# A change to a kernel

A Trainium2 kernel in raw Bass. Each change is traced through the code before it is run; then its result is given, and at the end why.

## The inputs

The reference program's inputs, by name, type and shape:

~~~text
L0_attn_x: float32 [2, 1024, 256]
L0_attn_W_in: float32 [1344, 256]
L0_attn_conv_w: float32 [768, 4]
L0_attn_dt_bias: float32 [64]
L0_attn_A_log: float32 [64]
L0_attn_D: float32 [64]
L0_attn_norm_w: float32 [512]
L0_attn_W_out: float32 [256, 512]
L0_ffn_w_gate: float32 [256, 8]
L0_ffn_w_gate_up: float32 [8, 256, 256]
L0_ffn_w_down: float32 [8, 128, 256]
L0_ffn_w_sh_gate_up: float32 [256, 1024]
L0_ffn_w_sh_down: float32 [512, 256]
L1_attn_w_qkv: float32 [768, 256]
L1_attn_b_qkv: float32 [768]
L1_attn_w_out: float32 [256, 256]
L1_attn_b_out: float32 [256]
L1_ffn_w1: float32 [1024, 256]
L1_ffn_b1: float32 [1024]
L1_ffn_w2: float32 [256, 1024]
L1_ffn_b2: float32 [256]
L2_attn_ln_scale: float32 [256]
L2_attn_ln_bias: float32 [256]
L2_attn_mix_k: float32 [256]
L2_attn_mix_v: float32 [256]
L2_attn_mix_r: float32 [256]
L2_attn_time_first: float32 [256]
L2_attn_time_decay: float32 [256]
L2_attn_Wk: float32 [256, 256]
L2_attn_Wv: float32 [256, 256]
L2_attn_Wr: float32 [256, 256]
L2_attn_Wo: float32 [256, 256]
L2_ffn_wq_gate: int32 [704, 256]
L2_ffn_s_gate: float32 [704]
L2_ffn_wq_up: int32 [704, 256]
L2_ffn_s_up: float32 [704]
L2_ffn_wq_down: int32 [256, 704]
L2_ffn_s_down: float32 [256]
L3_attn_ln1_g: float32 [256]
L3_attn_ln1_b: float32 [256]
L3_attn_ln2_g: float32 [256]
L3_attn_ln2_b: float32 [256]
L3_attn_tm_g: float32 [256]
L3_attn_tm_b: float32 [256]
L3_attn_time_decay: float32 [256]
L3_attn_time_first: float32 [256]
L3_attn_Wk: float32 [256, 256]
L3_attn_Wv: float32 [256, 256]
L3_attn_Wr: float32 [256, 256]
L3_attn_Wo: float32 [256, 256]
L3_attn_bo: float32 [256]
L3_attn_cm_g: float32 [256]
L3_attn_cm_b: float32 [256]
L3_attn_Wck: float32 [256, 1024]
L3_attn_Wcv: float32 [1024, 256]
L3_attn_Wcr: float32 [256, 256]
L3_ffn_router_weight: float32 [8, 256]
L3_ffn_router_bias: float32 [8]
L3_ffn_gate_up_proj: float32 [8, 256, 512]
L3_ffn_gate_up_proj_bias: float32 [8, 512]
L3_ffn_down_proj: float32 [8, 256, 256]
L3_ffn_down_proj_bias: float32 [8, 256]
~~~

## The kernel

This version passes the check below. Parts that the changes do not touch are left out, as marked.

~~~python
from contextlib import ExitStack
import concourse.bass as bass
from concourse import mybir
from concourse.alu_op_type import AluOpType as ALU
F32 = mybir.dt.float32
BF16 = mybir.dt.bfloat16
I32 = mybir.dt.int32
U32 = mybir.dt.uint32
ACT = mybir.ActivationFunctionType
AX = mybir.AxisListType
P = 128
BATCH, SEQ, DIM = 2, 1024, 256
TOKENS = BATCH * SEQ
TILES = TOKENS // P
GROUP = 512
GT = GROUP // P
HALVES = SEQ // GROUP
DK = DIM // P
HID, HEADS, HEAD_P, STATE, CONV_K = 512, 64, 8, 128, 4
# ... lines 20 to 22 left out
N_EXP = 8
# ... lines 24 to 47 left out
class Event:
    def __init__(self, sem, per, credit=0, base=0):
        self.sem, self.per, self.credit, self.base = sem, per, credit, base
    def grant(self, eng):
        eng.sem_inc(self.sem, self.credit)
    def done(self, trip, n=None):
        n = self.per - 1 if n is None else n
        return self.base + self.credit + trip * self.per + n + 1
    def room(self, trip, n=0):
        return self.base + trip * self.per + n + 1
# ... lines 58 to 63 left out
    def wait_filled(self, eng, trip, n):
        eng.wait_ge(self.filled.sem, self.filled.done(trip, n))
def spread(ap, axis, n):
    wide = ap.unsqueeze(axis)
    shape = list(wide.shape)
    shape[axis] = n
    return wide.broadcast_to(shape)
def layer0(nc, mem, ctx, io):
    sb, ps, sem = mem.scoped(ctx, "l0")
    BLK = 32
    NB = P // BLK
    PIECES, PH = 4, HEADS // 4
    NCH = GT
# ... lines 77 to 79 left out
    col, row = mem.col, mem.l0_row
    w, l1, moe = mem.l0, mem.l1, mem.moe
    before = sb("before", [P, 1, P])
    after = sb("after", [P, P])
    lower = mem.lower
    exp_a = sb("exp_a", [P, HEADS])
    stats = sb("stats", [P, TILES, 6])
    moments = sb("moments", [P, TILES, 2])
    rstd = sb("rstd", [P, TILES])
    xa = mem.xa
    xnT = sb("xnT", [P, DK, GROUP])
# ... lines 91 to 114 left out
    turn = sb("turn", [P, NB, BLK])
# ... lines 116 to 119 left out
    lmax = sb("lmax", [P, TILES])
# ... lines 121 to 131 left out
    gt, eq = [flat[:, i * 1024:(i + 1) * 1024].rearrange("p (t e f) -> p t e f", t=TILES, e=N_EXP) for i in range(2)]
# ... lines 133 to 139 left out
    lg, rank, chosen, first = [t.rearrange("p (t e) -> p t e", e=N_EXP) for t in tables[0:4]]
    prior = tables[4]
    count, upto, restart = [t.rearrange("p (e t) -> p e t", e=N_EXP) for t in tables[5:8]]
    xn = xa[:, 0:GT, :]
# ... lines 144 to 148 left out
    hmT = [xa[:, 4, i * P:(i + 1) * P] for i in range(2)]
    oe = [xa[:, 14 + i, :] for i in range(2)]
# ... lines 151 to 158 stand in the diff
        steps_at.setdefault(place, []).append(f)
    def tile_jobs(f):
        back = (("tx", f), ("gu", f - 1), ("dn", f - 3), ("th", f - 2))
        return [(job, i) for job, i in back if 0 <= i < MOE_TILES]
    names = [("xT", 0, k) for k in range(DK)]
# ... lines 164 to 192 left out
    jobs = Jobs(mem, banks, 1, order)
    mem.filled_base[0] -= GROUPS * NCH
    moments_ready = Event(mem.moments_ready, GROUPS, base=0 * GROUPS)
    rstd_ready = Event(mem.rstd_ready, GROUPS, base=0 * GROUPS)
# ... lines 197 to 213 left out
    bc_landed = [sem(f"l0_bc_landed{k}") for k in range(PIECES)]
    dd_ready = Event(sem("l0_dd_ready"), NCH * PIECES)
# ... lines 216 to 220 left out
    e_ready = Event(sem("l0_e_ready"), NCH * PIECES)
    m_ready = Event(sem("l0_m_ready"), NCH * PIECES)
    strip_done = Event(sem("l0_strip_done"), NCH * PIECES, credit=PIECES)
# ... lines 224 to 235 left out
    ranked = Event(sem("l0_ranked"), 1)
# ... lines 237 to 251 left out
    def _(sp):
# ... lines 253 to 318 left out
    def _(pe):
        def mm(out, lhsT, rhs, start=True, stop=True, **kw):
            return nc.tensor.matmul(out, lhsT, rhs, start=start, stop=stop, **kw)
# ... lines 322 to 379 left out
                    last = nc.tensor.transpose(jobs.bank(("tx", f))[:, k * P:(k + 1) * P],
                                               xg[f % 3][:, k * P:(k + 1) * P], ident[:, :])
# ... lines 382 to 561 left out
    def _(act):
# ... lines 563 to 667 left out
        for g in range(GROUPS):
# ... lines 669 to 686 left out
            for c in range(NCH):
# ... lines 688 to 694 left out
                act.wait_ge(strip_done.sem, strip_done.done(g, (c + 1) * PIECES - 1))
# ... lines 696 to 698 left out
                nc.scalar.activation(yd[:, :, :].rearrange("p a i -> p (a i)"), jobs.bank(("near", g, c)),
                                     ACT.Copy).then_inc(yd_ready.sem, 1)
# ... lines 701 to 716 left out
    def _(pool):
# ... lines 718 to 759 left out
        for n in range(GROUPS):
            pool.wait_ge(moments_ready.sem, moments_ready.done(0, n))
            tiles = slice(n * GT, (n + 1) * GT)
            nc.gpsimd.tensor_tensor(rstd[:, tiles], moments[:, tiles, 1], mem.neg_half[:, tiles], ALU.pow).then_inc(
                rstd_ready.sem, 1)
# ... lines 765 to 769 left out
        def out_scale(g, c):
            pool.wait_ge(ssq_ready.sem, ssq_ready.done(g, c))
            nc.gpsimd.tensor_tensor(yr[:, 1:2], yr[:, 0:1], mem.neg_half[:, 0:1], ALU.pow).then_inc(
                yr_ready.sem, 1)
        def differences(g, c):
            for k in range(PIECES):
                heads = slice(k * PH, (k + 1) * PH)
                pool.wait_ge(bc_landed[k], 16 * NB * (g * NCH + c + 1))
                nc.gpsimd.tensor_tensor(bc[:, k, :, :], bc[:, k, :, :], spread(lc[:, c, heads], 1, BLK),
                                        ALU.subtract).then_inc(dd_ready.sem, 1)
# ... lines 780 to 798 left out
        def scatter(t):
            if t == 0:
                pool.wait_ge(moe.slots_ready, 1)
                pool.wait_ge(cleared, 16 * CLEARS)
            for i in range(TOP_K):
                nc.gpsimd.indirect_dma_start(slots_in, bass.IndirectOffsetOnAxis(slot_u[:, i, t:t + 1], 0),
# ... lines 805 to 830 stand in the diff
                    differences(g, c + 1)
# ... lines 832 to 849 stand in the diff
        def down_add(g, n):
# ... lines 851 to 855 left out
        def out_stats(g, c):
            jobs.wait_filled(dve, 0, ("out", g, c))
            nc.vector.tensor_scalar(yr[:, 0:1], jobs.bank(("out", g, c))[:, 256:257], 1.0 / HID, 1e-5, ALU.mult,
                                    ALU.add).then_inc(ssq_ready.sem, 1)
# ... lines 860 to 865 left out
        def measure(n):
            for t in range(n * GT, (n + 1) * GT):
                nc.vector.bn_stats(stats[:, t, :], x[:, t, :])
            dve.drain()
            for t in range(n * GT, (n + 1) * GT):
                nc.vector.bn_aggr(moments[:, t, :], stats[:, t, :])
            dve.drain()
            tiles = slice(n * GT, (n + 1) * GT)
            nc.vector.tensor_scalar(moments[:, tiles, 1], moments[:, tiles, 1], 1e-5, None, ALU.add).then_inc(
                moments_ready.sem, 1)
        def normalise(g, dst, again=0):
            dve.wait_ge(rstd_ready.sem, rstd_ready.done(again, g))
            for t in range(GT):
                at = g * GT + t
                last = nc.vector.tensor_scalar(dst[:, t, :], x[:, at, :], moments[:, at, 0:1], rstd[:, at:at + 1],
                                               ALU.subtract, ALU.mult)
            return last
        def turned(name, g, dst):
# ... lines 884 to 886 left out
        def side(g):
            tiles = slice(g * GT, (g + 1) * GT)
# ... lines 889 to 896 left out
        def route():
# ... lines 898 to 911 left out
            dve.drain().then_inc(ranked.sem, 1)
# ... lines 913 to 921 left out
        def dispatch():
# ... lines 923 to 1075 left out
        def add(t):
            dve.wait_ge(moe.fetched[t], 16 * TOP_K)
            for i in range(TOP_K):
                dve.drain()
                last = nc.vector.scalar_tensor_tensor(out=x[:, t, :], in0=got[TOP_K * t + i],
                                                      scalar=share[:, i, t:t + 1], in1=x[:, t, :],
                                                      op0=ALU.mult, op1=ALU.add)
            last.then_inc(added.sem, 1)
# ... lines 1084 to 1099 left out
        def take_folds():
            for name, part in (("w_qk", l1.w_qk), ("w_vo", l1.w_vo)):
                jobs.wait_filled(dve, 0, name)
                nc.vector.tensor_copy(part.rearrange("p k n -> p (k n)"), jobs.bank(name))
                jobs.free(dve.drain(), name)
# ... lines 1105 to 1119 left out
        normalise(0, xa).then_inc(xa_ready.sem, 1)
# ... lines 1121 to 1125 left out
        for n in range(1, GROUPS):
            normalise(n, xa[:, n * GT:(n + 1) * GT, :]).then_inc(xa_ready.sem, 1)
# ... lines 1128 to 1148 left out
        for g in range(GROUPS):
# ... lines 1150 to 1165 left out
            for c in range(NCH):
# ... lines 1167 to 1173 left out
                next_state(g, c)
                near(g, c, 1)
# ... lines 1176 to 1182 stand in the diff
                near(g, c, 2)
# ... lines 1184 to 1190 stand in the diff
                    take_xs(g, c + 1)
                elif g + 1 < GROUPS:
                    turned("xT", g + 1, xnT)
                near(g, c, 3)
# ... lines 1195 to 1201 stand in the diff
                    if g == 0:
                        dve.wait_ge(moe.scattered, 16 * TOP_K * TILES)
                    else:
                        jobs.wait_filled(dve, 0, ("xT", g, DK - 1))
                    normalise(g + 1, xn).then_inc(xn_ready.sem, 1)
# ... lines 1207 to 1228 stand in the diff
class Jobs:
# ... lines 1230 to 1244 left out
    def bank(self, job):
        return self.banks[:, self.place[job][0], :]
# ... lines 1247 to 1251 left out
    def wait_filled(self, eng, trip, job):
        b, n = self.place[job]
        eng.wait_ge(self.filled[b].sem, self.filled[b].done(trip, n))
    def free(self, last, job):
        last.then_inc(self.freed[self.place[job][0]].sem, 1)
# ... lines 1257 to 1259 left out
def layer1(nc, mem, ctx, io):
    sb, ps, sem = mem.scoped(ctx, "l1")
    x, ident, ones, col, row, w = mem.x, mem.ident, mem.ones, mem.col, mem.row, mem.l1
    stats = sb("stats", [P, TILES, 6])
    moments = sb("moments", [P, TILES, 2])
    rstd = sb("rstd", [P, TILES])
    xn = mem.xa[:, 0:GT, :]
    xnT = sb("xnT", [P, DK, SEQ])
# ... lines 1268 to 1297 left out
    jobs = Jobs(mem, banks, BATCH, order)
    moments_ready = Event(mem.moments_ready, TILES // GT, base=1 * (TILES // GT))
    rstd_ready = Event(mem.rstd_ready, TILES // GT, base=1 * (TILES // GT))
# ... lines 1301 to 1313 left out
    def _(sp):
        mem.load_l2(sp, io)
    @block.tensor
    def _(pe):
        def mm(out, lhsT, rhs, start=True, stop=True):
            return nc.tensor.matmul(out, lhsT, rhs, start=start, stop=stop)
# ... lines 1320 to 1326 left out
                        last = nc.tensor.transpose(jobs.bank(("xnT", hf, k))[:, t * P:(t + 1) * P],
                                                   xn[:, t, k * P:(k + 1) * P], ident[:, :])
# ... lines 1329 to 1393 left out
    def _(act):
        with act.Fori(0, BATCH) as b:
            for hf in range(HALVES):
                half = slice(hf * GROUP, (hf + 1) * GROUP)
                jobs.wait_filled(act, b, ("xnT", hf, 1))
                nc.scalar.activation(xnT[:, 1, half], jobs.bank(("xnT", hf, 1)), ACT.Copy).then_inc(xnT_act.sem, 1)
                jobs.free(act.drain(), ("xnT", hf, 1))
                for m in range(DK):
                    jobs.wait_filled(act, b, ("q", hf, m))
                    nc.scalar.activation(qT[:, m, half], jobs.bank(("q", hf, m)), ACT.Identity,
                                         bias=q_bias[:, m:m + 1]).then_inc(q_ready.sem, 1)
                    jobs.free(act.drain(), ("q", hf, m))
                for f in range(FFN_BLK):
                    jobs.wait_filled(act, b, ("f", hf, f))
                    nc.scalar.activation(hT[:, f, :], jobs.bank(("f", hf, f)), ACT.Gelu,
                                         bias=col("b1", f)).then_inc(h_ready.sem, 1)
                    jobs.free(act.drain(), ("f", hf, f))
            def turn(qt):
# ... lines 1412 to 1487 left out
                nc.vector.tensor_copy(xnT[:, 0, hf * GROUP:(hf + 1) * GROUP], jobs.bank(("xnT", hf, 0))).then_inc(xnT_dve.sem, 1)
# ... lines 1489 to 1544 left out
def layer2(nc, mem, ctx, io):
    sb, ps, sem = mem.scoped(ctx, "l2")
    x, ident, ones, col, row, w = mem.x, mem.ident, mem.ones, mem.col, mem.row, mem.l2
    groups = BATCH * HALVES
    stats = sb("stats", [P, TILES, 6])
    moments = sb("moments", [P, TILES, 2])
    rstd = sb("rstd", [P, TILES])
    moments2 = sb("moments2", [P, GT, 2])
    rstd2 = sb("rstd2", [P, GT])
    xn = sb("xn", [P, GT, DIM])
    xnT = sb("xnT", [P, DK, GROUP])
# ... lines 1556 to 1587 left out
    jobs = Jobs(mem, banks, 1, [(n, i % 8) for i, n in enumerate(names)])
    moments_ready = Event(mem.moments_ready, TILES // GT, base=2 * (TILES // GT))
    rstd_ready = Event(mem.rstd_ready, TILES // GT, base=2 * (TILES // GT))
# ... lines 1591 to 1611 left out
        def mm(out, lhsT, rhs, start=True, stop=True):
            return nc.tensor.matmul(out, lhsT, rhs, start=start, stop=stop)
# ... lines 1614 to 1692 left out
            nc.scalar.activation(xnT[:, 1, :], jobs.bank(("xnT", g, 1)), ACT.Copy).then_inc(xT_act.sem, 1)
# ... lines 1694 to 1740 left out
    def _(dve):
# ... lines 1742 to 1778 left out
            nc.vector.tensor_copy(xnT[:, 0, :], jobs.bank(("xnT", g, 0))).then_inc(xT_dve.sem, 1)
# ... lines 1780 to 1794 left out
        def add(name, g):
            if name == "down":
                dve.wait_ge(skip_added.sem, skip_added.done(g))
            for t in range(GT // 2):
                jobs.wait_filled(dve, 0, (name, g, t))
                xt = x[:, g * GT + 2 * t:g * GT + 2 * t + 2, :]
                last = nc.vector.tensor_tensor(xt, xt, jobs.bank((name, g, t)).rearrange(
                    "p (t d) -> p t d", t=2), ALU.add)
                jobs.free(last, (name, g, t))
            dve.drain()
        def mix(g, i, name):
# ... lines 1806 to 1927 left out
        last = groups - 1
# ... lines 1929 to 1937 left out
GROUPS = TOKENS // GROUP
# ... lines 1939 to 1955 left out
def layer3(nc, mem, ctx, io, out):
    sb, ps, sem = mem.scoped(ctx, "l3")
    x, ident, ones, col, row, w = mem.x, mem.ident, mem.ones, mem.col, mem.row, mem.l3
    stats = sb("stats", [P, GT, 6])
    moments = sb("moments", [P, GT, 2])
    rstd = sb("rstd", [P, GT])
    xn = mem.xa
    tmp = sb("tmp", [P, GT, DIM])
    xnT = sb("xnT", [P, DK, GROUP])
    xlT = sb("xlT", [P, DK, 1 + GROUP])
    mixT = sb("mixT", [P, DK, GROUP])
    dec = sb("dec", [P, DK, SEQ])
    junk = sb("junk", [P, GROUP])
    toT = sb("toT", [P, DK, GROUP])
# ... lines 1970 to 1978 stand in the diff
    keep = sb("keep", [P, DK])
    kcT = mem.region_c[:, 0:CM_BLK * GROUP].rearrange("p (a n) -> p a n", a=CM_BLK)
    rT = mem.region_c[:, CM_BLK * GROUP:CM_BLK * GROUP + DK * SEQ].rearrange("p (a n) -> p a n", a=DK)
    lg = sb("lg", [P, TILES, N_EXP])
    rank = sb("rank", [P, TILES, N_EXP])
    chosen = sb("chosen", [P, TILES, N_EXP])
    first = sb("first", [P, TILES, N_EXP])
# ... lines 1986 to 2012 left out
    PAIRS = len(got) // TOP_K
# ... lines 2014 to 2025 stand in the diff
              15: [("turn_l", 3)], 16: [("mix", 3)], 17: [("time_row", 1), ("scale", 2)], 18: [("turn", 2)],
              19: [("no", 2)], 21: [("nc", 2)], 23: [("turn_c", 2), ("scale", 3)], 25: [("turn", 3)],
              26: [("no", 3)], 28: [("nc", 3)]}
    for i in range(MOE_TILES + 2):
        PLAN += moe_slot(i) + beside.get(i, [])
    PLAN += [("fetch", t) for t in range(TILES)] + [("kc", 2)] + [("add", t) for t in range(2)]
# ... lines 2032 to 2034 left out
    for step, n in PLAN:
# ... lines 2036 to 2045 left out
        elif step in ("tx", "gu", "th", "dn"):
# ... lines 2047 to 2049 left out
        elif step == "turn":
            names += [("to", n, t) for t in range(GT // 2)]
        elif step == "turn_c":
            names += [("xc", n, k) for k in range(DK)]
        elif step == "kc":
            names += [("rc", n, t) for t in range(GT // 2)] + [("kc", n, f) for f in range(CM_BLK)]
# ... lines 2056 to 2062 stand in the diff
    rstd_ready = Event(mem.rstd_ready, len(norm_steps), base=3 * (TILES // GT))
    normed = [(step, n) for step, n in PLAN if step in ("nx", "nm", "nc")]
    normed_at = {step: i for i, step in enumerate(normed)}
# ... lines 2066 to 2073 stand in the diff
    consts_ready = sem("l3_consts_ready")
    owner_ready = sem("l3_owner_ready")
# ... lines 2076 to 2095 left out
    def _(sp):
# ... lines 2097 to 2109 left out
        for i in range(MOE_TILES + 2):
            if i + 3 < MOE_TILES:
                jobs.wait_filled(sp, 0, ("tx", i))
# ... lines 2113 to 2123 left out
    def _(pe):
        def mm(out, lhsT, rhs, start=True, stop=True):
            return nc.tensor.matmul(out, lhsT, rhs, start=start, stop=stop)
# ... lines 2127 to 2132 left out
                jobs.fill(last, (name, g, k))
        def turn_x(g):
# ... lines 2135 to 2151 stand in the diff
            jobs.fill(mm(jobs.bank("counts")[:, P:2 * P], ones[:, 0:P], every), "counts")
        def tx(i):
            pe.wait_ge(moe.xg_landed[i % 3], xg_base + 16 * (i // 3 + 1))
            jobs.wait_room(pe, 0, ("tx", i))
            for k in range(DK):
                last = nc.tensor.transpose(jobs.bank(("tx", i))[:, k * P:(k + 1) * P], xg[i % 3][:, k * P:(k + 1) * P],
# ... lines 2158 to 2189 left out
            jobs.fill(last, ("dn", i))
        def turn_l(g):
# ... lines 2192 to 2199 stand in the diff
                for n in range(DK):
                    jobs.wait_room(pe, 0, (name, g, n))
# ... lines 2202 to 2205 left out
        def time_row(b):
            pe.wait_ge(vmix_ready.sem, vmix_ready.done(0, b))
            jobs.wait_room(pe, 0, ("time_row", b))
# ... lines 2209 to 2213 left out
        def turn(g):
# ... lines 2215 to 2224 left out
        def turn_c(g):
# ... lines 2226 to 2233 stand in the diff
                    at = 1 + (2 * t + i) * P
                    for k in range(DK):
                        last = mm(jobs.bank(("rc", g, t))[:, i * DIM:(i + 1) * DIM], xcT[:, k, at:at + P],
                                  w.cr[:, k, :], k == 0, k == DK - 1)
                jobs.fill(last, ("rc", g, t))
# ... lines 2239 to 2254 left out
        parts = {"turn_x": turn_x, "route": route, "dispatch": dispatch, "tx": tx, "gu": gu, "th": th, "dn": dn,
# ... lines 2256 to 2258 left out
        for step, n in PLAN:
            if step in parts:
                parts[step](n)
# ... lines 2262 to 2272 stand in the diff
            for k in range(DK):
# ... lines 2274 to 2286 stand in the diff
            half = slice(hf * GROUP, (hf + 1) * GROUP)
# ... lines 2288 to 2291 left out
        def tx(i):
            jobs.wait_filled(act, 0, ("tx", i))
            if i >= 2:
                jobs.wait_filled(act, 0, ("gu", i - 2))
            nc.scalar.activation(xgT[i % 2].rearrange("p k t -> p (k t)"), jobs.bank(("tx", i))[:, 0:DIM],
                                 ACT.Copy).then_inc(xgT_ready.sem, 1)
            jobs.free(act.drain(), ("tx", i))
        def sigmoid(i):
            act.wait_ge(g_ready.sem, g_ready.done(0, i))
            nc.scalar.activation(s_[:, :], g_[:, i % 2, :], ACT.Sigmoid, scale=ALPHA).then_inc(s_ready.sem, 1)
        def th(i):
# ... lines 2303 to 2305 left out
            nc.scalar.activation(hT[i % 2].rearrange("p k t -> p (k t)"), jobs.bank(("th", i))[:, 0:DIM],
                                 ACT.Copy).then_inc(hT_ready.sem, 1)
            jobs.free(act.drain(), ("th", i))
        def dn(i):
# ... lines 2310 to 2312 left out
            nc.scalar.activation(oe[i % 2], jobs.bank(("dn", i))[:, 0:DIM], ACT.Copy).then_inc(oe_ready.sem, 1)
            jobs.free(act.drain(), ("dn", i))
        def scale(g):
# ... lines 2316 to 2319 left out
            for k in range(DK):
                last = nc.scalar.activation(toT[:, k, :], rT[:, k, hf * GROUP:(hf + 1) * GROUP], ACT.Copy,
                                            scale=ucol[:, k:k + 1])
            last.then_inc(to_ready.sem, 1)
            act.drain()
        def turn_c(g):
            jobs.wait_filled(act, 0, ("xc", g, 1))
# ... lines 2327 to 2333 stand in the diff
                jobs.wait_filled(act, 0, ("rc", g, t))
                nc.scalar.activation(rc[:, 2 * t:2 * t + 2, :].rearrange("p t d -> p (t d)"),
                                     jobs.bank(("rc", g, t)), ACT.Sigmoid).then_inc(rc_ready.sem, 1)
                jobs.free(act.drain(), ("rc", g, t))
# ... lines 2338 to 2343 left out
        parts = {"turn_x": turn_x, "dispatch": decays, "weights": weights, "turn_l": turn_l, "mix": mix,
# ... lines 2345 to 2349 left out
    def _(pool):
        def consts(_):
# ... lines 2352 to 2366 left out
        def power(step):
            def one(g):
                n = norm_at[step, g]
                pool.wait_ge(moments_ready.sem, moments_ready.done(0, n))
# ... lines 2371 to 2376 stand in the diff
            for t in range(2 * g, 2 * g + 2):
                for i in range(TOP_K):
                    nc.gpsimd.indirect_dma_start(mem.slots_in, bass.IndirectOffsetOnAxis(slot_u[:, i, t:t + 1], 0),
                                                 xn[:, t, :], None).then_inc(moe.scattered, 16)
        def fetch(t):
            if t == 0:
                for i in range(2):
                    pool.wait_ge(moe.oe_out[i], oe_base[i] + 16 * ((MOE_TILES - i + 1) // 2))
                pool.wait_ge(h_ready.sem, h_ready.done(0))
            if t >= PAIRS:
                pool.wait_ge(added.sem, added.done(0, t - PAIRS))
            for i in range(TOP_K):
# ... lines 2389 to 2395 stand in the diff
                parts[step](n)
    @block.vector
    def _(dve):
        def measure(src, eps):
            for t in range(GT):
                nc.vector.bn_stats(stats[:, t, :], src(t))
            dve.drain()
            for t in range(GT):
                nc.vector.bn_aggr(moments[:, t, :], stats[:, t, :])
            dve.drain()
            nc.vector.tensor_scalar(moments[:, :, 1], moments[:, :, 1], eps, None, ALU.add).then_inc(
                moments_ready.sem, 1)
        def normalise(n, src, dst, gain=None, shift=None):
            if gain:
                for t in range(GT):
                    nc.vector.scalar_tensor_tensor(out=dst(t), in0=src(t), scalar=moments[:, t, 0:1], in1=row(gain),
                                                   op0=ALU.subtract, op1=ALU.mult)
                dve.drain()
            dve.wait_ge(rstd_ready.sem, rstd_ready.done(0, n))
            for t in range(GT):
                if gain:
                    last = nc.vector.scalar_tensor_tensor(out=dst(t), in0=dst(t), scalar=rstd[:, t:t + 1],
                                                          in1=row(shift), op0=ALU.mult, op1=ALU.add)
                else:
# ... lines 2420 to 2455 stand in the diff
            jobs.wait_filled(dve, 0, "counts")
# ... lines 2457 to 2501 left out
        def weights(_):
# ... lines 2503 to 2514 left out
        def bias(_):
# ... lines 2516 to 2543 left out
        def norm_m(g):
            measure(lambda t: tmp[:, t, :], L3_EPS)
            normalise(norm_at["nm", g], lambda t: tmp[:, t, :], lambda t: tmp[:, t, :]).then_inc(normed_ready.sem, 1)
        def turn_l(g):
            jobs.wait_filled(dve, 0, ("xl", g, 0))
# ... lines 2549 to 2557 stand in the diff
            for k in range(DK):
                nc.vector.scalar_tensor_tensor(out=mixT[:, k, :], in0=xlT[:, k, 1:], scalar=col("l3_time_first", k),
                                               in1=mixT[:, k, :], op0=ALU.mult, op1=ALU.add)
            nc.vector.tensor_copy(xlT[:, :, 0:1], xlT[:, :, GROUP:])
            dve.drain().then_inc(mix_ready.sem, 1)
        def mix(g):
# ... lines 2564 to 2574 left out
        def time_row(b):
# ... lines 2576 to 2578 left out
            jobs.wait_filled(dve, 0, ("time_row", b))
            bo = COL_AT["bo"]
            nc.vector.tensor_tensor(ucol[:, :], jobs.bank(("time_row", b))[:, 0:DK], mem.cols[:, bo:bo + DK],
                                    ALU.add).then_inc(u_row_ready.sem, 1)
            jobs.free(dve.drain(), ("time_row", b))
        def turn(g):
# ... lines 2585 to 2597 left out
        def norm_c(g):
            measure(lambda t: tmp[:, t, :], L3_EPS)
            normalise(norm_at["nc", g], lambda t: tmp[:, t, :], lambda t: tmp[:, t, :]).then_inc(normed_ready.sem, 1)
        def turn_c(g):
            jobs.wait_filled(dve, 0, ("xc", g, 0))
# ... lines 2603 to 2609 stand in the diff
            for f in range(CM_BLK):
                dve.wait_ge(relu_ready.sem, relu_ready.done(0, g * CM_BLK + f))
                if f == CM_BLK - 1:
                    if g % HALVES == 0:
                        nc.vector.tensor_copy(xcT[:, :, 0:1], xcT[:, :, GROUP:])
# ... lines 2615 to 2630 left out
        def add(t):
            dve.wait_ge(moe.fetched[t % PAIRS], fetched_base + 16 * TOP_K * (t // PAIRS + 1))
            for i in range(TOP_K):
                last = nc.vector.scalar_tensor_tensor(out=x[:, t, :], in0=got[TOP_K * (t % PAIRS) + i],
                                                      scalar=share[:, i, t:t + 1], in1=x[:, t, :],
                                                      op0=ALU.mult, op1=ALU.add)
# ... lines 2637 to 2643 stand in the diff
        mix_ready.grant(dve)
        tf = COL_AT["l3_time_first"]
        nc.vector.tensor_scalar(keep[:, :], mem.cols[:, tf:tf + DK], -1.0, 1.0, ALU.mult, ALU.add)
        dve.wait_ge(mem.row_ready, 16)
        for step, n in PLAN:
# ... lines 2649 to 2659 left out
class Memory(Named):
    def __init__(self, nc, ctx):
        self.nc, self.ctx = nc, ctx
    def scoped(self, ctx, prefix):
        nc = self.nc
        def sb(name, shape, dt=F32):
            return ctx.enter_context(nc.sbuf_tensor(f"{prefix}_{name}", shape, dt))
        def ps(name, shape, dt=F32):
            return ctx.enter_context(nc.psum_tensor(name, shape, dt))
        def sem(name):
            return self.ctx.enter_context(nc.semaphore(name))
        return sb, ps, sem
    def after_l0(self):
        sb, _, sem = self.scoped(self.ctx, "mid")
# ... lines 2674 to 2681 left out
        w.sem = sem("w_l2")
        w = self.l3 = Named()
        w.sem, w.loads = sem("w_l3"), 9
# ... lines 2685 to 2714 left out
    def col(self, name, n=0):
        at = COL_AT[name] + n
        return self.cols[:, at:at + 1]
# ... lines 2718 to 2720 left out
    def row(self, name):
        at = ROW_AT[name]
        return self.rows[:, at:at + dict(ROWS)[name]]
def start_up(mem):
    sb, _, sem = mem.scoped(mem.ctx, "all")
    mem.x = sb("x", [P, TILES, DIM])
    mem.ident = sb("ident", [P, P])
    mem.ones = sb("ones", [P, P])
    mem.neg_half = sb("neg_half", [P, TILES])
    mem.lower = sb("lower", [P, N_EXP, N_EXP])
    mem.cols = sb("cols", [P, N_COLS])
    mem.l0_rows = sb("l0_rows", [P, N_L0_ROWS])
    mem.x_ready, mem.col_ready = sem("x_ready"), sem("col_ready")
    mem.l0_row_ready, mem.row_ready = sem("l0_row_ready"), sem("row_ready")
    mem.moments_ready, mem.rstd_ready = sem("moments_ready"), sem("rstd_ready")
    mem.const_ready, mem.n_const = sem("const_ready"), 1
    mem.psum_filled = [sem(f"psum_filled{b}") for b in range(8)]
    mem.psum_freed = [sem(f"psum_freed{b}") for b in range(8)]
    mem.filled_base, mem.freed_base = [0] * 8, [0] * 8
# ... lines 2740 to 2746 left out
    mem.slots_in = mem.nc.dram_tensor("slots_in", (MOE_TILES * P, DIM), F32).ap()
    mem.slots_out = mem.nc.dram_tensor("slots_out", (MOE_TILES * P, DIM), F32).ap()
    mem.xa = sb("xa", [P, TILES, DIM])
    mem.region_a = sb("region_a", [P, 13088])
    mem.region_b = sb("region_b", [P, 6144])
# ... lines 2752 to 2758 left out
    mem.v_bias, mem.q_bias = w.out[:, 0, :], take(1, DK)[:, 0, :]
# ... lines 2760 to 2763 left out
    mem.l0_e = take(4, 512).rearrange("p a (h i) -> p a h i", h=16)
    mem.l0_bc = take(4, 512).rearrange("p a (i h) -> p a i h", h=16)
# ... lines 2766 to 2768 left out
    l1.sem, l1.fold_sem = sem("w_l1"), sem("w_l1_fold")
# ... lines 2770 to 2780 left out
        mem = Memory(nc, whole)
# ... lines 2782 to 2790 left out
def lay_out(v):
# ... lines 2792 to 2798 left out
    def turned(m):
# ... lines 2800 to 2802 left out
    parts = {
# ... lines 2804 to 2851 left out
~~~

## The check

Each version is built for the chip and then run in the instruction-level simulator with its race detector on. The run must end, and the outputs must be finite and agree with the reference within bounds. A version can fail by a data race, a semaphore race, a deadlock, NaN or inf, wrong values, a read of memory that it has not written, or a refusal by the build. The simulator fills memory that was never written with NaN and refuses most reads of bytes that still belong to an earlier tile.

## Change 1, to the kernel above

~~~diff
--- before.py
+++ after.py
@@ -151,8 +151,9 @@
     lc_d = nc.dram_tensor("l0_lc_rows", (GROUPS, PIECES, GT, P * PH), F32).ap()
     banks = ps("l0_banks", [P, 8, GROUP])
     STEPS = MOE_TILES + 3
-    places = [(g, c, k) for g in range(GROUPS - 1) for c in range(NCH) for k in range(PIECES) if (g, c) >= (0, 3)]
-    places = sorted(places + [places[4 * i + 6] for i in range(STEPS - len(places))])
+    places = [(g, c, k) for g in range(GROUPS - 1) for c in range(NCH) for k in range(PIECES)
+              if (0, 3) <= (g, c) < (GROUPS - 2, NCH - 1)]
+    places = sorted(places + [places[3 * i + 2] for i in range(STEPS - len(places))])
     assert len(places) == STEPS
     steps_at = {}
     for f, place in enumerate(places):
@@ -805,26 +806,30 @@
                                              xa[:, t, :], None).then_inc(moe.scattered, 16)
         def fetch(t):
             if t == 0:
+                jobs.wait_filled(pool, 0, ("xT", GROUPS - 1, DK - 1))
+            if t == GT // 2:
                 for i in range(2):
                     pool.wait_ge(moe.oe_out[i], 16 * ((MOE_TILES - i + 1) // 2))
-                jobs.wait_filled(pool, 0, ("xT", GROUPS - 1, DK - 1))
             for i in range(TOP_K):
                 nc.gpsimd.indirect_dma_start(got[TOP_K * t + i], None, slots_out,
                                              bass.IndirectOffsetOnAxis(slot_u[:, i, t:t + 1], 0)).then_inc(
                     moe.fetched[t], 16)
-        late = {0: ((8, 9), (10, 11)), 1: ((12, 13), (14, 15))}
+        late = {0: ((6,), (7, 8)), 1: ((9, 10), (11, 12)), 2: ((13, 14, 15), ())}
         for g in range(GROUPS):
             if g == 0:
-                for t in range(2 * GT):
+                for t in range(GT):
                     scatter(t)
             if g == GROUPS - 1:
-                for t in range(2 * GT):
+                for t in range(2 * GT, 3 * GT):
                     fetch(t)
             differences(g, 0)
             if g == GROUPS - 1:
-                for t in range(2 * GT, 3 * GT):
+                for t in (12, 13, 14, 15, 0, 1):
                     fetch(t)
             weigh(g, 0)
+            if g == 0:
+                for t in range(GT, GT + 2):
+                    scatter(t)
             for c in range(NCH):
                 ahead, behind = late.get(c, ((), ())) if g == 0 else ((), ())
                 if c + 1 < NCH:
@@ -832,18 +837,14 @@
                     for t in ahead:
                         scatter(t)
                     weigh(g, c + 1)
+                elif g == GROUPS - 2:
+                    for t in range(GT // 2, 2 * GT):
+                        fetch(t)
                 if c > 0:
                     out_scale(g, c - 1)
                 gate(g, c)
                 for t in behind:
                     scatter(t)
-                if g == GROUPS - 1:
-                    for t in ((12, 13), (14,), (15,), ())[c]:
-                        fetch(t)
-            if g == GROUPS - 1:
-                pool.wait_ge(moments_ready.sem, moments_ready.done(1, 0))
-                nc.gpsimd.tensor_tensor(rstd[:, 0:GT], moments[:, 0:GT, 1], mem.neg_half[:, 0:GT], ALU.pow).then_inc(
-                    rstd_ready.sem, 1)
             out_scale(g, NCH - 1)
     @block.vector
     def _(dve):
@@ -1176,7 +1177,7 @@
                 for f in steps_at.get((g, c, 0), []):
                     tile_step(f)
                 if g == GROUPS - 1:
-                    add(4 * c + 0)
+                    add((4 * c + 0 + 2) % TILES)
                 if c > 1:
                     out_add(g, c - 2)
                 from_chunk(g, c)
@@ -1184,7 +1185,7 @@
                 for f in steps_at.get((g, c, 1), []):
                     tile_step(f)
                 if g == GROUPS - 1:
-                    add(4 * c + 1)
+                    add((4 * c + 1 + 2) % TILES)
                 if c == 0:
                     down_add(g, 2 * SHARED - 2)
                 if c + 1 < NCH:
@@ -1195,7 +1196,7 @@
                 for f in steps_at.get((g, c, 2), []):
                     tile_step(f)
                 if g == GROUPS - 1:
-                    add(4 * c + 2)
+                    add((4 * c + 2 + 2) % TILES)
                 if c + 1 < NCH:
                     take_cb(g, c + 1)
                 if c == NCH - 2 and g + 1 < GROUPS:
@@ -1207,22 +1208,21 @@
                 for f in steps_at.get((g, c, 3), []):
                     tile_step(f)
                 if g == GROUPS - 1:
-                    add(4 * c + 3)
+                    add((4 * c + 3 + 2) % TILES)
                 if c == 0:
                     down_add(g, 2 * SHARED - 1)
                 if c > 0:
                     out_stats(g, c - 1)
-                if (g, c) == (GROUPS - 1, 1):
-                    measure(0)
                 if (g, c) == (GROUPS - 1, 2):
                     thresholds()
                     quantise(0)
             take_y(g, NCH - 1)
             out_add(g, NCH - 2)
+        measure(0)
+        take_folds()
         normalise(0, xn, 1)
-        take_folds()
+        out_stats(GROUPS - 1, NCH - 1)
         quantise(1)
-        out_stats(GROUPS - 1, NCH - 1)
         out_add(GROUPS - 1, NCH - 1)
         take_biases()
         dve.drain()
@@ -1970,9 +1970,13 @@
     x2 = sb("x2", [P, GT, DIM])
     xcT = sb("xcT", [P, DK, 1 + GROUP])
     rc = sb("rc", [P, GT, DIM])
-    lmax = sb("lmax", [P, GT])
-    pairs = GT * N_EXP * N_EXP
-    gt, eq = [junk[:, i * pairs:(i + 1) * pairs].rearrange("p (t e f) -> p t e f", e=N_EXP, f=N_EXP) for i in range(2)]
+    lmax = sb("lmax", [P, TILES])
+    moments_x = sb("moments_x", [P, TILES, 2])
+    rstd_x = sb("rstd_x", [P, TILES])
+    pairs = TILES * N_EXP * N_EXP
+    gt, eq = [b[:, 0:pairs].rearrange("p (t e f) -> p t e f", e=N_EXP, f=N_EXP)
+              for b in (rc[:, :, :].rearrange("p t d -> p (t d)"), xcT[:, :, :].rearrange("p k n -> p (k n)"))]
+    rows_T = [xnT, mixT]
     vm = sb("vm", [P, HALVES, DK])
     vmix = sb("vmix", [P, DK])
     ucol = sb("ucol", [P, DK])
@@ -2014,12 +2018,12 @@
     bias_d = nc.dram_tensor("l3_bias_rows", (3, N_EXP * (2 * I_BLK * P + DIM)), BF16).ap()
     n_gu = N_EXP * 2 * I_BLK * P
     banks = ps("l3_banks", [P, 8, GROUP])
-    PLAN = [("nx", 0), ("nx", 1), ("consts", 0), ("turn_x", 0), ("nx", 2), ("route", 0), ("turn_x", 1), ("bias", 0),
-            ("nx", 3), ("route", 1), ("turn_x", 2), ("ml", 0), ("nl", 0), ("route", 2), ("turn_x", 3), ("nm", 0),
-            ("route", 3), ("dispatch", 0), ("scatter", 0), ("turn_l", 0), ("ml", 1), ("nl", 1), ("mix", 0),
-            ("scatter", 1), ("nm", 1), ("turn_l", 1), ("scatter", 2), ("scatter", 3), ("weights", 0), ("mix", 1),
-            ("scatter", 4), ("scatter", 5), ("time_row", 0), ("scale", 0), ("scatter", 6), ("turn", 0), ("no", 0),
-            ("scatter", 7), ("nc", 0), ("tx", 0)]
+    PLAN = [("mx", 0), ("mx", 1), ("nx", 0), ("turn_x", 0), ("mx", 2), ("nx", 1), ("turn_x", 1), ("route", 0),
+            ("mx", 3), ("consts", 0), ("nx", 2), ("turn_x", 2), ("route", 1), ("nx", 3), ("turn_x", 3), ("route", 2),
+            ("route", 3), ("rank", 0), ("ml", 0), ("dispatch", 0), ("scatter", 0), ("nl", 0), ("bias", 0), ("nm", 0),
+            ("scatter", 1), ("turn_l", 0), ("ml", 1), ("nl", 1), ("mix", 0), ("scatter", 2), ("nm", 1), ("scatter", 3),
+            ("turn_l", 1), ("weights", 0), ("mix", 1), ("scatter", 4), ("scatter", 5), ("time_row", 0), ("scale", 0),
+            ("scatter", 6), ("turn", 0), ("no", 0), ("scatter", 7), ("nc", 0), ("tx", 0)]
     beside = {0: [("turn_c", 0)], 1: [("kc", 0), ("scale", 1)], 3: [("turn", 1)], 4: [("vc", 0), ("no", 1)],
               5: [("nc", 1)], 6: [("turn_c", 1)], 7: [("kc", 1), ("ml", 2)], 8: [("nl", 2)], 9: [("nm", 2)],
               10: [("vc", 1)], 11: [("turn_l", 2)], 12: [("mix", 2), ("ml", 3)], 13: [("nl", 3)], 14: [("nm", 3)],
@@ -2056,7 +2060,7 @@
         elif step == "vc":
             names += [("vc", n, t) for t in range(GT // 2)]
     jobs = Jobs(mem, banks, 1, [(n, i % 8) for i, n in enumerate(names)])
-    measured = {"nx": "nx", "ml": "nl", "nm": "nm", "turn": "turn", "nc": "nc"}
+    measured = {"mx": "nx", "ml": "nl", "nm": "nm", "turn": "turn", "nc": "nc"}
     norm_steps = [(measured[step], n) for step, n in PLAN if step in measured]
     norm_at = {step: i for i, step in enumerate(norm_steps)}
     moments_ready = Event(mem.moments_ready, len(norm_steps), base=3 * (TILES // GT))
@@ -2066,8 +2070,8 @@
     normed_ready = Event(sem("l3_normed_ready"), len(normed))
     turns = [(step, n) for step, n in PLAN if step in ("turn_x", "turn_l", "turn_c")]
     turned_at = {step: i for i, step in enumerate(turns)}
-    turned_dve = Event(sem("l3_turned_dve"), len(turns))
-    turned_act = Event(sem("l3_turned_act"), len(turns))
+    turned_0 = Event(sem("l3_turned_0"), len(turns))
+    turned_1 = Event(sem("l3_turned_1"), len(turns))
     mix_ready = Event(sem("l3_mix_ready"), GROUPS, credit=1)
     ranked = Event(sem("l3_ranked"), GROUPS)
     dec_then_exp = sem("l3_dec_then_exp")
@@ -2135,17 +2139,17 @@
             pe.wait_ge(normed_ready.sem, normed_ready.done(0, normed_at["nx", g]))
             turn_all("xnT", g, xn, g * GT)
         def route(g):
-            pe.wait_ge(turned_dve.sem, turned_dve.done(0, turned_at["turn_x", g]))
-            pe.wait_ge(turned_act.sem, turned_act.done(0, turned_at["turn_x", g]))
+            pe.wait_ge(turned_0.sem, turned_0.done(0, turned_at["turn_x", g]))
+            pe.wait_ge(turned_1.sem, turned_1.done(0, turned_at["turn_x", g]))
             jobs.wait_room(pe, 0, ("route", g))
             for t in range(GT):
                 for k in range(DK):
-                    last = mm(jobs.bank(("route", g))[:, N_EXP * t:N_EXP * (t + 1)], xnT[:, k, t * P:(t + 1) * P],
+                    last = mm(jobs.bank(("route", g))[:, N_EXP * t:N_EXP * (t + 1)], rows_T[g % 2][:, k, t * P:(t + 1) * P],
                               w.router[:, k, :], k == 0, k == DK - 1)
             jobs.fill(last, ("route", g))
         def dispatch(_):
             pe.wait_ge(consts_ready, 1)
-            pe.wait_ge(ranked.sem, ranked.done(0, GROUPS - 1))
+            pe.wait_ge(ranked.sem, 1)
             jobs.wait_room(pe, 0, "counts")
             every = chosen[:, :, :].rearrange("p t e -> p (t e)")
             mm(jobs.bank("counts")[:, 0:P], prior[:, :], every)
@@ -2192,8 +2196,8 @@
             pe.wait_ge(normed_ready.sem, normed_ready.done(0, normed_at["nm", g]))
             turn_all("xl", g, tmp, 0)
         def mix(g):
-            pe.wait_ge(turned_dve.sem, turned_dve.done(0, turned_at["turn_l", g]))
-            pe.wait_ge(turned_act.sem, turned_act.done(0, turned_at["turn_l", g]))
+            pe.wait_ge(turned_0.sem, turned_0.done(0, turned_at["turn_l", g]))
+            pe.wait_ge(turned_1.sem, turned_1.done(0, turned_at["turn_l", g]))
             for name, m, src in (("v", w.v, xlT[:, :, 1:]), ("r", w.r, mixT)):
                 if name == "r":
                     pe.wait_ge(mix_ready.sem, mix_ready.done(0, g))
@@ -2226,8 +2230,8 @@
             pe.wait_ge(normed_ready.sem, normed_ready.done(0, normed_at["nc", g]))
             turn_all("xc", g, tmp, 0)
         def channel_in(g):
-            pe.wait_ge(turned_dve.sem, turned_dve.done(0, turned_at["turn_c", g]))
-            pe.wait_ge(turned_act.sem, turned_act.done(0, turned_at["turn_c", g]))
+            pe.wait_ge(turned_0.sem, turned_0.done(0, turned_at["turn_c", g]))
+            pe.wait_ge(turned_1.sem, turned_1.done(0, turned_at["turn_c", g]))
             for t in range(GT // 2):
                 jobs.wait_room(pe, 0, ("rc", g, t))
                 for i in range(2):
@@ -2262,11 +2266,12 @@
     @block.scalar
     def _(act):
         def turn_x(g):
-            jobs.wait_filled(act, 0, ("xnT", g, 1))
-            if g > 0:
-                jobs.wait_filled(act, 0, ("route", g - 1))
-            nc.scalar.activation(xnT[:, 1, :], jobs.bank(("xnT", g, 1)), ACT.Copy).then_inc(turned_act.sem, 1)
-            jobs.free(act.drain(), ("xnT", g, 1))
+            if g > 1:
+                jobs.wait_filled(act, 0, ("route", g - 2))
+            for k, turned in enumerate((turned_0, turned_1)):
+                jobs.wait_filled(act, 0, ("xnT", g, k))
+                nc.scalar.activation(rows_T[g % 2][:, k, :], jobs.bank(("xnT", g, k)), ACT.Copy).then_inc(turned.sem, 1)
+                jobs.free(act.drain(), ("xnT", g, k))
         def decays(_):
             act.wait_ge(consts_ready, 1)
             steps = toT[:, :, :].rearrange("p a n -> p (a n)")
@@ -2274,13 +2279,13 @@
                 nc.scalar.activation(dec[:, k, :], steps, ACT.Exp, scale=col("l3_time_decay", k))
             act.drain().then_inc(dec_then_exp, 1)
         def weights(_):
-            act.wait_ge(ranked.sem, ranked.done(0, GROUPS - 1))
+            act.wait_ge(ranked.sem, 1)
             nc.scalar.activation(lg[:, :, :], lg[:, :, :], ACT.Exp).then_inc(dec_then_exp, 1)
         def turn_l(g):
             jobs.wait_filled(act, 0, ("xl", g, 1))
             act.wait_ge(mix_ready.sem, mix_ready.room(0, g))
             nc.scalar.activation(xlT[:, 1, 1:], jobs.bank(("xl", g, 1)), ACT.Identity, bias=col("tm_b", 1),
-                                 scale=col("tm_g", 1)).then_inc(turned_act.sem, 1)
+                                 scale=col("tm_g", 1)).then_inc(turned_1.sem, 1)
             jobs.free(act.drain(), ("xl", g, 1))
         def mix(g):
             hf = g % HALVES
@@ -2327,7 +2332,7 @@
             if g > 0:
                 act.wait_ge(kc_ready.sem, kc_ready.done(0, g * CM_BLK - 1))
             nc.scalar.activation(xcT[:, 1, 1:], jobs.bank(("xc", g, 1)), ACT.Identity, bias=col("cm_b", 1),
-                                 scale=col("cm_g", 1)).then_inc(turned_act.sem, 1)
+                                 scale=col("cm_g", 1)).then_inc(turned_1.sem, 1)
             jobs.free(act.drain(), ("xc", g, 1))
         def channel_in(g):
             for t in range(GT // 2):
@@ -2371,6 +2376,11 @@
                 nc.gpsimd.tensor_tensor(rstd[:, :], moments[:, :, 1], mem.neg_half[:, 0:GT], ALU.pow).then_inc(
                     rstd_ready.sem, 1)
             return one
+        def power_x(g):
+            tiles = slice(g * GT, (g + 1) * GT)
+            pool.wait_ge(moments_ready.sem, moments_ready.done(0, norm_at["nx", g]))
+            nc.gpsimd.tensor_tensor(rstd_x[:, tiles], moments_x[:, tiles, 1], mem.neg_half[:, 0:GT], ALU.pow).then_inc(
+                rstd_ready.sem, 1)
         def scatter(g):
             if g == 0:
                 pool.wait_ge(moe.slots_ready, 2)
@@ -2389,7 +2399,7 @@
                 nc.gpsimd.indirect_dma_start(got[TOP_K * (t % PAIRS) + i], None, mem.slots_out,
                                              bass.IndirectOffsetOnAxis(slot_u[:, i, t:t + 1], 0)).then_inc(
                     moe.fetched[t % PAIRS], 16)
-        parts = {"consts": consts, "nx": power("nx"), "ml": power("nl"), "nm": power("nm"),
+        parts = {"consts": consts, "mx": power_x, "ml": power("nl"), "nm": power("nm"),
                  "turn": power("turn"), "nc": power("nc"), "scatter": scatter, "fetch": fetch}
         for step, n in PLAN:
             if step in parts:
@@ -2420,36 +2430,43 @@
                     last = nc.vector.tensor_scalar(dst(t), src(t), moments[:, t, 0:1], rstd[:, t:t + 1],
                                                    ALU.subtract, ALU.mult)
             return last
+        def measure_x(g):
+            tiles = range(g * GT, (g + 1) * GT)
+            for t in tiles:
+                nc.vector.bn_stats(stats[:, t - g * GT, :], x[:, t, :])
+            dve.drain()
+            for t in tiles:
+                nc.vector.bn_aggr(moments_x[:, t, :], stats[:, t - g * GT, :])
+            dve.drain()
+            var = moments_x[:, g * GT:(g + 1) * GT, 1]
+            nc.vector.tensor_scalar(var, var, 1e-5, None, ALU.add).then_inc(moments_ready.sem, 1)
         def norm_x(g):
-            measure(lambda t: x[:, g * GT + t, :], 1e-5)
-            normalise(norm_at["nx", g], lambda t: x[:, g * GT + t, :], lambda t: xn[:, g * GT + t, :]).then_inc(
-                normed_ready.sem, 1)
-        def turn_x(g):
-            jobs.wait_filled(dve, 0, ("xnT", g, 0))
-            nc.vector.tensor_copy(xnT[:, 0, :], jobs.bank(("xnT", g, 0))).then_inc(turned_dve.sem, 1)
-            jobs.free(dve.drain(), ("xnT", g, 0))
+            dve.wait_ge(rstd_ready.sem, rstd_ready.done(0, norm_at["nx", g]))
+            for t in range(g * GT, (g + 1) * GT):
+                last = nc.vector.tensor_scalar(xn[:, t, :], x[:, t, :], moments_x[:, t, 0:1], rstd_x[:, t:t + 1],
+                                               ALU.subtract, ALU.mult)
+            last.then_inc(normed_ready.sem, 1)
         def route(g):
-            tiles = slice(g * GT, (g + 1) * GT)
-            l4 = lg[:, tiles, :]
             jobs.wait_filled(dve, 0, ("route", g))
-            last = nc.vector.tensor_tensor(l4, jobs.bank(("route", g))[:, 0:GT * N_EXP].rearrange(
-                "p (t e) -> p t e", e=N_EXP), spread(row("router_bias"), 1, GT), ALU.add)
+            last = nc.vector.tensor_tensor(lg[:, g * GT:(g + 1) * GT, :], jobs.bank(("route", g))[
+                :, 0:GT * N_EXP].rearrange("p (t e) -> p t e", e=N_EXP), spread(row("router_bias"), 1, GT), ALU.add)
             jobs.free(last, ("route", g))
-            dve.drain()
-            nc.vector.tensor_reduce(lmax[:, :], l4, AX.X, ALU.max)
-            a, c = spread(l4, 2, N_EXP), spread(l4, 3, N_EXP)
-            nc.vector.tensor_tensor(gt[:, :, :, :], a, c, ALU.is_gt)
-            nc.vector.tensor_tensor(eq[:, :, :, :], a, c, ALU.is_equal)
-            dve.drain()
-            nc.vector.tensor_tensor(l4, l4, spread(lmax[:, :], 2, N_EXP), ALU.subtract)
-            nc.vector.tensor_tensor(eq[:, :, :, :], eq[:, :, :, :], spread(mem.lower[:, :, :], 1, GT), ALU.mult)
-            dve.drain()
-            nc.vector.tensor_tensor(gt[:, :, :, :], gt[:, :, :, :], eq[:, :, :, :], ALU.add)
-            dve.drain()
-            nc.vector.tensor_reduce(rank[:, tiles, :], gt[:, :, :, :], AX.X, ALU.add)
-            dve.drain()
-            nc.vector.tensor_scalar(chosen[:, tiles, :], rank[:, tiles, :], 2.0, None, ALU.is_lt)
-            nc.vector.tensor_scalar(first[:, tiles, :], rank[:, tiles, :], 1.0, None, ALU.is_lt)
+        def rank_all(_):
+            dve.drain()
+            nc.vector.tensor_reduce(lmax[:, :], lg[:, :, :], AX.X, ALU.max)
+            a, c = spread(lg[:, :, :], 2, N_EXP), spread(lg[:, :, :], 3, N_EXP)
+            nc.vector.tensor_tensor(gt, a, c, ALU.is_gt)
+            nc.vector.tensor_tensor(eq, a, c, ALU.is_equal)
+            dve.drain()
+            nc.vector.tensor_tensor(lg[:, :, :], lg[:, :, :], spread(lmax[:, :], 2, N_EXP), ALU.subtract)
+            nc.vector.tensor_tensor(eq, eq, spread(mem.lower[:, :, :], 1, TILES), ALU.mult)
+            dve.drain()
+            nc.vector.tensor_tensor(gt, gt, eq, ALU.add)
+            dve.drain()
+            nc.vector.tensor_reduce(rank[:, :, :], gt, AX.X, ALU.add)
+            dve.drain()
+            nc.vector.tensor_scalar(chosen[:, :, :], rank[:, :, :], 2.0, None, ALU.is_lt)
+            nc.vector.tensor_scalar(first[:, :, :], rank[:, :, :], 1.0, None, ALU.is_lt)
             dve.drain().then_inc(ranked.sem, 1)
         def dispatch(_):
             dve.wait_ge(consts_ready, 1)
@@ -2549,9 +2566,9 @@
             if g % HALVES == 0:
                 nc.vector.memset(xlT[:, :, 0:1], 0.0)
             nc.vector.tensor_scalar(xlT[:, 0, 1:], jobs.bank(("xl", g, 0)), col("tm_g", 0), col("tm_b", 0),
-                                    ALU.mult, ALU.add).then_inc(turned_dve.sem, 1)
+                                    ALU.mult, ALU.add).then_inc(turned_0.sem, 1)
             jobs.free(dve.drain(), ("xl", g, 0))
-            dve.wait_ge(turned_act.sem, turned_act.done(0, turned_at["turn_l", g]))
+            dve.wait_ge(turned_1.sem, turned_1.done(0, turned_at["turn_l", g]))
             for k in range(DK):
                 nc.vector.tensor_scalar(mixT[:, k, :], xlT[:, k, 0:GROUP], keep[:, k:k + 1], None, ALU.mult)
             dve.drain()
@@ -2603,7 +2620,7 @@
             if g == 0:
                 nc.vector.memset(xcT[:, :, 0:1], 0.0)
             nc.vector.tensor_scalar(xcT[:, 0, 1:], jobs.bank(("xc", g, 0)), col("cm_g", 0), col("cm_b", 0),
-                                    ALU.mult, ALU.add).then_inc(turned_dve.sem, 1)
+                                    ALU.mult, ALU.add).then_inc(turned_0.sem, 1)
             jobs.free(dve.drain(), ("xc", g, 0))
             jobs.wait_filled(dve, 0, ("xc", g, 1))
         def channel_in(g):
@@ -2637,7 +2654,7 @@
                 if i + 1 < TOP_K:
                     dve.drain()
             last.then_inc(added.sem, 1)
-        parts = {"nx": norm_x, "turn_x": turn_x, "route": route, "dispatch": dispatch, "weights": weights,
+        parts = {"mx": measure_x, "nx": norm_x, "route": route, "rank": rank_all, "dispatch": dispatch, "weights": weights,
                  "bias": bias, "gu": gu, "act": activate, "ml": measure_l, "nl": norm_l, "nm": norm_m, "no": norm_o, "turn_l": turn_l, "mix": mix,
                  "time_row": time_row, "turn": turn, "nc": norm_c, "turn_c": turn_c, "kc": channel_in, "vc": channel_out, "add": add}
         jobs.grant(dve)
~~~

### Trace

1. The diff, hunk by hunk.
- Layer 0 `places`: the MoE steps now end before chunk (2,3).
- Pool `fetch`: the `xT` wait stays at `t == 0`, the `oe_out` wait moves to `t == GT // 2`.
- Pool loop: scatters and fetches are reordered. The block at `g == GROUPS - 1` that waits on `moments_ready.done(1, 0)` and increments `rstd_ready` is removed.
- DVE: `add` indices are rotated by 2. `measure(0)` moves after the loop, followed by `take_folds()` and `normalise(0, xn, 1)`.
- Layer 3 buffers: `lmax` widens, `moments_x` and `rstd_x` are new, `gt`/`eq` alias `rc` and `xcT`, and `rows_T = [xnT, mixT]`.
- PLAN gains `mx` and `rank`; `measured` maps `mx` to `nx`.
- `turned_dve`/`turned_act` are renamed `turned_0`/`turned_1`.
- PE `route` reads `rows_T[g % 2]`; `dispatch` and `weights` wait on `ranked` at 1.
- ACT `turn_x` copies both banks.
- Pool gains `power_x`; DVE gains `measure_x`, a new `norm_x` and `rank_all`.

2. Constants: TILES = 16, GT = 4, NCH = 4, GROUPS = 2048 / 512 = 4, PIECES = 4.

3. `places`. The old list runs over (0,3), (1,0..3), (2,0..3): 9 chunks, 36 places. The new list stops before (2,3): 8 chunks, 32 places. The extras are `places[3 * i + 2]`, legal up to index 31, so i ≤ 9 and at most 10 extras. The old form `4 * i + 6` ≤ 35 allowed at most 8 extras, so STEPS ≤ 44. MOE_TILES is left out. STEPS up to 42 builds; 43 or 44 would raise an index error. With TOP_K = 2 (`rank < 2.0`) there are 4096 rows, or 32 tiles, plus padding for 8 experts. MOE_TILES = 39 gives STEPS = 42 and last index 29; MOE_TILES = 40 would give STEPS = 43 and index 32. The constant is not printed, so this stays an open minor risk of a build failure.

4. Scatter coverage at g = 0: 0..3, then 4, 5, then 6, 7, 8 at c = 0, 9..12 at c = 1, and 13, 14, 15 as `ahead` at c = 2, inside `c + 1 < NCH`. All 16 are issued. DVE at (0,2) waits `moe.scattered` at `16 * TOP_K * TILES`. Pool at c = 2 issues its scatters after `differences(0, 3)` and before `weigh(0, 3)`. The waits behind `bc_landed` on SP are left out, so a cycle there cannot be shown.

5. Fetch coverage: 2..7 at (2,3), 8..11 at g = 3, then 12..15, 0, 1. The first fetch is t = 2, which carries the `oe_out` wait; all `dn` steps now end at (2,2). `fetch(0)` carries the `xT` wait and precedes `fetch(1)`. The `add` order is 2, 3, ..., 15, 0, 1, and each index has a fetch with `16 * TOP_K` increments. Which bytes `got` aliases is left out.

6. The removed Pool block. Does anything still supply the fifth `rstd_ready` increment of layer 0? The event is `Event(mem.rstd_ready, GROUPS, base=0 * GROUPS)`, so per = 4, credit = 0, base = 0. `normalise(0, xn, 1)` executes `dve.wait_ge(rstd_ready.sem, rstd_ready.done(again, g))` with again = 1, g = 0: 0 + 0 + 1·4 + 0 + 1 = 5.

7. Increments of `rstd_ready` in layer 0. The Pool loop `for n in range(GROUPS)` gives four increments, bringing the semaphore to 4. In the passing code the fifth came from `nc.gpsimd.tensor_tensor(rstd[:, 0:GT], moments[:, 0:GT, 1], ...).then_inc(rstd_ready.sem, 1)` under `if g == GROUPS - 1`. The diff deletes it. After the change the Pool function goes from `scatter(t)` to `out_scale(g, NCH - 1)` and ends at `@block.vector`; no added line in layer 0 increments `rstd_ready`. Any increment hidden in the left-out lines is unchanged by the diff, and the passing count of 4 + 1 = 5 matches the wait, so none is needed to explain the old code.

8. Does that count agree with layer 1's `base=1 * (TILES // GT)` = 4? Layer 1's `done(0, 0)` = 5, the same value. Layer 0 performs the first norm of layer 1 ahead of time: `measure(0)` takes `moments_ready` to 5, Pool took `rstd_ready` to 5, and `xn` is the same `mem.xa[:, 0:GT, :]` in both layers. The constants agree.

9. Can a later increment meet the wait? Layer 1's Pool code is left out and unchanged. Its further increments follow `moments_ready` values of 6 and above, which come from DVE instructions standing behind the blocked wait in DVE program order. The value 5 itself belonged to layer 0's Pool block. DVE therefore executes `measure(0)`, raises `moments_ready` to 5, runs `take_folds()`, and stops at `rstd_ready >= 5` with the semaphore at 4.

10. The other side of the cycle. The diff also moves `out_stats(GROUPS - 1, NCH - 1)` to directly after `normalise(0, xn, 1)`. Pool's last call `out_scale(3, 3)` waits `ssq_ready.done(3, 3)`, which only `out_stats(3, 3)` increments. Pool thus cannot leave layer 0 before DVE passes `normalise`. Even a layer 1 Pool increment at `moments_ready` = 5 would be unreachable. DVE waits on Pool and Pool waits on DVE, on every schedule.

11. Layer 3 space and shapes. `pairs` = 16·8·8 = 1024; `rc` holds 4·256 = 1024 floats and `xcT` 2·513 = 1026, so both views fit. Growth is 48 + 128 + 64 = 240 bytes per partition. The new operands are SBUF on Pool and SBUF or PSUM on ACT and DVE, all legal.

12. Layer 3 norms. `norm_steps` keeps the order of `mx` 0..3, then `ml` 0. `measure_x` drains after `bn_stats` and after `bn_aggr`, so `stats` is free for the next call. `norm_x(g)` waits on `rstd_ready.done(0, norm_at["nx", g])`, raised by `power_x(g)` after `moments_ready`; that chain also orders the `moments_x` reads.

13. `rows_T`. ACT overwrites `rows_T[g % 2]` for g = 2, 3 after `wait_filled(("route", g - 2))`, the last PE reader. DVE rewrites `mixT` in `turn_l(0)` after its own `route(3)` waited on the route fill. Each `turn_x` increments `turned_0` and `turned_1` once, so `turned_at` counts hold.

14. `ranked` is now incremented once, by `rank_all`, and both waiters use 1. `eq` in `xcT` and `gt` in `rc` are last read before a `dve.drain()`, well ahead of `turn_c(0)`, which memsets column 0 afresh.

15. Weighing. Layer 3 shows no fault and is never reached. The index error of step 3 depends on an unprinted constant, and possible races on `got` in step 5 are not shown by the printed lines. The missing fifth `rstd_ready` increment is certain: DVE is expected to stall in `normalise(0, xn, 1)` at the end of layer 0 while Pool stalls in `out_scale(3, 3)`. The forecast is a deadlock.

Verdict before the run: it deadlocks (chance of passing: 3 in 100).

### Result

The version deadlocked.

~~~text
DeadlockException: Deadlock detected!
simulate(): machine quiescent with 12 timeline(s) still parked — deadlock:
  Core 0: DVE waits for PL, PL waits for DVE.
  The program has branches, so an instruction said to be still to come may never run.
  Core 0: DVE is stuck at I-8841 (TensorScalarPtr, kernel.py:881): rstd_ready (Sem105) is 4 and must be >= 5. PL I-9650 (TensorTensor, kernel.py:1438) would add 1, but comes 6 instructions after I-7032, where PL is stuck; 26 more instructions would add to it.
  Core 0: PL is stuck at I-7032 (TensorTensor, kernel.py:773): l0_ssq_ready (Sem195) is 15 and must be >= 16. DVE I-8846 (TensorScalarPtr, kernel.py:859) would add 1, but comes 4 instructions after I-8841, where DVE is stuck.
  Core 0: PE is stuck at I-8867 (EventSemaphore, just after kern
~~~

## Trying a fix

Steps 6 to 10 found this fault: `rstd_ready` (4, needing 5) parks DVE in `normalise(0, xn, 1)`, and `l0_ssq_ready` (15, needing 16) parks Pool in `out_scale(3, 3)`. The deleted Pool block must return before `out_scale`, since DVE reaches `out_stats(3, 3)` only after `normalise`.

~~~diff
--- before.py
+++ after.py
@@ -846,4 +846,8 @@
                 for t in behind:
                     scatter(t)
+            if g == GROUPS - 1:
+                pool.wait_ge(moments_ready.sem, moments_ready.done(1, 0))
+                nc.gpsimd.tensor_tensor(rstd[:, 0:GT], moments[:, 0:GT, 1], mem.neg_half[:, 0:GT], ALU.pow).then_inc(
+                    rstd_ready.sem, 1)
             out_scale(g, NCH - 1)
     @block.vector
~~~

`measure(0)` raises `moments_ready` to 5 before DVE's blocked wait, so Pool can supply the fifth `rstd_ready` increment and DVE then reaches `out_stats(3, 3)`. Pool has already issued `gate(3, 3)` and `out_scale(3, 2)`, the second of which DVE likely needs before `measure(0)`. The 27 later increments fit as 3, 4 and 20 in layers 1 to 3. A hidden race in the moved fetches or in layer 3 remains possible, but a pass is likelier. Chance of passing: 82 in 100.

The patched version passed the check.

The pass confirms that the restored block closes the deadlock, and that the rest of the change meets the check with it; no hunk was tested alone, and nothing was run on a chip. The patch cures the fault and keeps the rotated `add` order. It adds no wait for `measure(0)` that Pool's last `out_scale` did not already have: that call waits for `out_stats(3, 3)`, which follows `measure(0)` on DVE. That DVE needs `out_scale(3, 2)` first is a guess at left-out lines.

## Why change 1 failed

The rule comes from the code: a wait is never met when the increments it still needs stand behind a wait that only later instructions of the blocked engine can meet. Before the change, `out_stats` also followed `normalise`; the Pool block, issued before the last `out_scale`, protected that order. It also supplied the fresh `rstd` that `normalise` reads. A chip would hang too (not run): the Trainium skill, "Debugging Trainium Hangs", lists unsatisfiable semaphore waits as a cause.

The trace in hindsight. Steps 6, 7 and 10 decided the case and hold. Step 9 rested on left-out layer 1 lines. The forecast's split of the later increments, 3, 4 and 20, fits its guess that layer 1's Pool starts at a later norm.

Step 3's index doubt is settled, since the kernel built. Steps 4 and 5 left the SP waits and the aliasing of `got` open, and step 15 found no fault in layer 3; the patched version passed with all of these parts in place.

To carry over. When a change removes a block that ends in `.then_inc(sem, 1)`, recount the increments of that semaphore against every wait that remains. Then check whether the increment that is still needed stands behind a wait that only instructions after the blocked one can meet.
